# A change to a kernel

A Trainium2 kernel in raw Bass for eight cores. Each change is traced through the code before it is run; then its result is given, and at the end why.

## The inputs

The reference program's inputs, by name, type and shape, before any split over the cores:

~~~text
L0_attn_x: float32 [4, 2048, 2048]
L0_attn_wq: float32 [2048, 2048]
L0_attn_bq: float32 [2048]
L0_attn_wk: float32 [2048, 2048]
L0_attn_bk: float32 [2048]
L0_attn_wv: float32 [2048, 2048]
L0_attn_bv: float32 [2048]
L0_attn_gq: float32 [2048]
L0_attn_gk: float32 [2048]
L0_attn_w_mix: float32 [1, 5]
L0_attn_wo: float32 [2048, 2048]
L0_attn_bo: float32 [2048]
L0_ffn_w1: float32 [5632, 2048]
L0_ffn_w2: float32 [5632, 2048]
L0_ffn_w3: float32 [2048, 5632]
~~~

## The kernel

This version passes the check below. Parts that the changes do not touch are left out, as marked.

~~~python
import math
import numpy as np
import ml_dtypes
import concourse.bass as bass
import concourse.mybir as mybir
from concourse.bass_utils import run_bass_kernel_spmd
from contextlib import ExitStack
F32 = mybir.dt.float32
BF16 = mybir.dt.bfloat16
AX = mybir.AxisListType
ALU = mybir.AluOpType
ACT = mybir.ActivationFunctionType
L = 2048
DM = 2048
H = 16
HD = 128
HID = 5632
# ... lines 18 to 21 left out
EPS_FFN = 1e-8
CH_SHIFTS = [0, 1, 2, 4, 8]
def compute_seq_shifts(num_shifts, max_len=2048):
# ... lines 25 to 30 left out
    else:
        positive = sorted(set((max(1, round(math.exp(math.log(max_s) * i / (half - 1)))) for i in range(half))))
        while len(positive) < half:
# ... lines 34 to 40 left out
            if not new_vals:
                v = positive[-1] + 1
                while len(positive) + len(new_vals) < half and v <= max_s:
# ... lines 44 to 51 left out
SEQ_SHIFTS = compute_seq_shifts(16, 2048)
NS = len(SEQ_SHIFTS)
DUP = 48
# ... lines 55 to 60 stand in the diff
    for si, s in enumerate(SEQ_SHIFTS):
        for t in range(8):
            use.setdefault(((t - s) // 8, (t - s) % 8), []).append((si, t))
    out = []
    for o in sorted({o for o, _ in use}):
# ... lines 66 to 72 stand in the diff
            out.append((o, tps[base], [use[(o, tp)] for tp in tps[base:base + m]]))
            base += m
    return out
GROUPS = key_groups()
NG = len(GROUPS)
OFFS = sorted({g[0] for g in GROUPS})
def row_of(o):
    r = DUP + (o if o >= -DUP else o + 256)
    assert 0 <= r and r + 128 <= NW
# ... lines 82 to 92 left out
_c = 0
# ... lines 94 to 98 left out
NCH = _c
SWAPS = [S for S in range(1, 20) if STRIPS[S][3] != STRIPS[S - 1][3]]
NU = 8 * NSTRIP
NQ0 = 160
# ... lines 103 to 106 left out
S_OF = {(s[0], s[1], s[3]): i for i, s in enumerate(STRIPS)}
DV_N, AC_N, SQ_N = {}, {}, {}
for _u in range(NU):
# ... lines 110 to 119 left out
for _u in range(NU):
# ... lines 121 to 126 left out
def feed_table():
# ... lines 128 to 132 left out
    for tb in range(1, 8):
        for q in range(4):
            per.setdefault(tb - 1, []).append(("X", 0, tb, q))
    for tb in range(8):
        for q in range(4):
            per.setdefault(8 * SWAPS[0] - 7 + tb, []).append(("X", 1, tb, q))
    for S in range(1, NSTRIP):
# ... lines 140 to 142 left out
        for i in range(len(STRIPS[S][2])):
            if S <= 20:
                at = fu - 7 + i if i < 6 else fu - 1
            else:
                at = fu - 8 + i
            per.setdefault(at, []).append(("W", S, i))
    out = []
    for at in sorted(per):
# ... lines 151 to 153 left out
FEED = feed_table()
NF = len(FEED)
# ... lines 156 to 163 left out
PAIRS = [(gi, bi, si, t) for gi, g in enumerate(GROUPS) for bi, prs in enumerate(g[2]) for (si, t) in prs]
NP = len(PAIRS)
# ... lines 166 to 170 left out
    for _i in range(NP):
        if _st >= 1 and not by_dve(_i):
            PROD[(_st, _i)] = len(PROD)
GP = [0]
for _g in GROUPS:
    GP.append(GP[-1] + sum(len(x) for x in _g[2]))
RUNS = []
GR = [0]
# ... lines 179 to 181 left out
        for _i in range(0, len(_bt), 2):
# ... lines 183 to 187 left out
NR = len(RUNS)
assert sum(r[4] for r in RUNS) == NP
# ... lines 190 to 194 left out
SC_FROM = [8 * (max(S_OF[("K", st, 0)], S_OF[("K", st, 1)], S_OF[("Q", st, 0)]) + 1) + 1 for st in range(4)]
AV_FROM = [8 * (max(S_OF[("V", st, 0)], S_OF[("V", st, 1)]) + 1) + 1 for st in range(4)]
def make_plan():
# ... lines 198 to 206 left out
    while nu < NU:
# ... lines 208 to 254 left out
        if u is not None:
# ... lines 256 to 258 left out
    assert pos == len(BG) and not trq
    return slots, av_end
PLAN, AV_END = make_plan()
NSLOT = len(PLAN)
SLOT_OF = {s["u"]: v for v, s in enumerate(PLAN) if s["u"] is not None}
SM_SLOT = {}
for _v, _s in enumerate(PLAN):
    for _i in range(*_s["bg"]):
        if BG[_i][0] == "sma":
            SM_SLOT[BG[_i][1]] = _v
TR_N = {}
for _s in PLAN:
# ... lines 271 to 296 stand in the diff
FW_N = {f: i for i, f in enumerate(FW)}
GC = 4
def ap(t, off, dims, p0=0, np_=128):
    a = t.ap()
    return bass.AP(tensor=a.tensor, offset=a.offset + p0 * a.ap[0][0] + off,
                   ap=[[a.ap[0][0], np_]] + [list(d) for d in dims])
def dap(t_ap, off, dims):
    return bass.AP(tensor=t_ap.tensor, offset=off, ap=[list(d) for d in dims])
def build_nc(debug=False):
    nc = bass.Bass("TRN2", target_bir_lowering=False)
    ins = {}
    for nm, shp in [
# ... lines 309 to 311 left out
        ("bq", [DM]), ("bk", [DM]), ("bv", [DM]), ("bo", [DM]), ("gq", [DM]), ("gk", [DM]),
        ("wmix", [1, 5]), ("w1", [44, 128, 2048]), ("w2", [44, 128, 2048]), ("w3", [44, 128, 2048]),
        ("cid", [128, 128]), ("cones", [128, 128]),
    ]:
        ins[nm] = nc.dram_tensor(nm, shp, F32, kind="ExternalInput").ap()
    y_out = nc.dram_tensor("y", [8, 128, 2048], F32, kind="ExternalOutput").ap()
    k_h = nc.dram_tensor("k_h", [4, 8, NW, 512], F32).ap()
    v_h = nc.dram_tensor("v_h", [4, 8, NW, 512], F32).ap()
    rk_h = nc.dram_tensor("rk_h", [NW, 8], F32).ap()
    xs_h = nc.dram_tensor("xs_h", [2, 8, 128, 4096], BF16).ap()
    ao_h = nc.dram_tensor("ao_h", [2, 128, 4096], F32).ap()
    p_h = nc.dram_tensor("p_h", [4, 8, 128, 512], F32).ap()
# ... lines 324 to 326 left out
    def sb(name, cols, dt=F32, at=None):
        nb = cols * (2 if dt == BF16 else 4)
        if at is None:
            at = o[0]
            o[0] += (nb + 31) // 32 * 32
            assert o[0] <= top, name
        return nc.alloc_sbuf_tensor_at(name, [128, cols], dt, offset=at)
    ident = sb("ident", 128)
# ... lines 335 to 341 stand in the diff
    rr = sb("rr", 24)
    rt = sb("rt", 24)
    rkg = sb("rkg", len(OFFS) * 8)
    rmat = sb("rmat", 128)
    mx = sb("mx", 32)
    lnst = sb("lnst", 8 * 24, at=o_gacc)
    lnmv = sb("lnmv", 16, at=o_gacc + 8 * 24 * 4)
    lnrs = sb("lnrs", 16, at=o_gacc + 8 * 24 * 4 + 64)
    lnst2 = sb("lnst2", 8 * 24, at=o_gacc + 1024)
    lnmv2 = sb("lnmv2", 16, at=o_gacc + 1024 + 768)
    lnrs2 = sb("lnrs2", 16, at=o_gacc + 1024 + 768 + 64)
    xs = sb("xs", 32768, BF16)
    o_acc = o[0]
    acc = sb("acc", 16384)
    ab = [sb("ab0", 4096, at=o_acc), sb("ab1", 4096, at=o_acc + 49152)]
    kv = sb("kv", 6144, at=o_acc + 16384)
    cst = sb("cst", 2048, at=o_acc + 40960)
    o_w = o[0]
    ws = sb("ws", RW * 1024, BF16)
    o_stg = o[0]
    stg = sb("stg", 2048)
    ev = sb("ev", 1024)
    pad = sb("pad", 544)
    o_sc = o[0]
    sc = sb("sc", 2048)
    gam = sb("gam", 2048)
    fw = sb("fw", 4096, at=o_sc)
    q12 = [sb("q12_%d" % i, 2048, BF16, at=o_w + 2048 * s) for i, s in enumerate((10, 12, 16, 18))]
    qa = sb("qa", 1024, BF16, at=o_w + 2048 * 14)
# ... lines 371 to 376 stand in the diff
    pair = es.enter_context(nc.psum_tensor("pair", [128, 1024], F32))
    bank += [pair[:, 0:512], pair[:, 512:1024]]
# ... lines 379 to 384 stand in the diff
    pe_u = sem("pe_u")
    pe_w = sem("pe_w")
# ... lines 387 to 389 left out
    dv_q = sem("dv_q")
    k_st = [[sem("k_st%d%d" % (st, b)) for b in range(2)] for st in range(4)]
# ... lines 392 to 398 stand in the diff
    gam_ld = [sem("gam_ld%d" % i) for i in range(GB)]
# ... lines 400 to 406 stand in the diff
    dv_r = sem("dv_r")
    ac_r = sem("ac_r")
# ... lines 409 to 413 left out
    pe_tr = sem("pe_tr")
    ac_tr = sem("ac_tr")
    dv_tr = sem("dv_tr")
# ... lines 417 to 419 left out
    dv_xr = sem("dv_xr")
# ... lines 421 to 437 left out
    def wait_unit(e, u):
        e.wait_ge(pe_w if PU[u][0] == "w" else pe_u, PU[u][1])
# ... lines 440 to 442 left out
        elif u in DV_N:
# ... lines 444 to 449 left out
        kind, st, _, half, tb = unit(u)
# ... lines 451 to 472 left out
    def bank_of(u):
        return bank[bank_no(u)]
    def bank_before(u):
        return next((w for w in range(u - 1, max(u - 8, -1), -1) if bank_no(w) == bank_no(u)), None)
    def cst_ap(i, off=0, dims=None):
        dims = dims or [[1, 512]]
        return ap(cst, i * 512 + off, dims) if i < 4 else ap(sc, 1536 + off, dims)
    def xs_ap(tb, lo, j, n=1):
        return ap(xs, tb * 4096 + lo * 2048 + j * 128, [[1, 128 * n]])
    def w_ap(ci, lo):
# ... lines 483 to 490 stand in the diff
    def piece_dst(k, lo):
        f = FEED[k]
        if f[0] == "W":
# ... lines 494 to 505 stand in the diff
    Q_CNT = {st: 16 * (st + 1) for st in range(4)}
    BV_CNT = {0: 48, 1: 80, 2: 80, 3: 80}
# ... lines 508 to 511 left out
    def _(e):
# ... lines 513 to 517 left out
        def proj(u):
            kind, st, js, half, tb = unit(u)
            S = u // 8
            if bank_before(u) is not None:
                wait_evac(e, bank_before(u))
                if u == NL0:
                    e.wait_ge(dv_p, 4 * NP)
            bk = bank_of(u)
            if u >= NQ0:
                p = (u - NQ0) // 32
                need = max(TR_N[(s_, t_)] for s_ in PARTS[p] for t_ in range(8)) + 1
                if need > st_["tr"]:
                    e.wait_ge(dv_tr, need)
                    st_["tr"] = need
            n = len(js)
            for i, j in enumerate(js):
# ... lines 534 to 537 left out
                elif S in SWAPS and j == 0:
# ... lines 539 to 543 left out
                if tb == 7 and LASTW[S]:
                    m.then_inc(pe_w, 1)
                elif i == n - 1:
                    m.then_inc(pe_u, 1)
        def tr_ao(st, tb):
            n = TR_N[(st, tb)]
            if n == TR_BEFORE:
                e.wait_ge(dv_g, 2)
            elif n == 0:
# ... lines 553 to 569 stand in the diff
            for ds in range(4):
                n = NTR0 + 4 * tb + ds
                e.wait_ge(dv_tr, n - 1)
                for h in range(4):
                    m = e.transpose(bank[6 + n % 2][:, h * 128:(h + 1) * 128],
                                    ap(acc, ds * 4096 + tb * 512 + h * 128, [[1, 128]]), ident[:])
                m.then_inc(pe_tr, 1)
        XB = (2, 3)
        YB = (4, 5)
        def first(c, q):
            w, hf = q % 2, q // 2
            bk = bank[(YB if w else XB)[hf]]
            if c == 0:
                if w == 0:
                    e.wait_ge(dv_tr, NTR0 + 16 + 16 * hf)
                wait_evac(e, NU - 6 + ((YB if w else XB)[hf] - (NU - 6) % 6) % 6)
            elif w == 0:
                e.wait_ge(ac_sg, 2 * (c - 1) + hf + 1)
            else:
                e.wait_ge(dv_mu, 2 * (c - 1) + hf + 1)
            for j in range(16):
                if hf == 0 and j % 8 == 0:
                    e.wait_ge(dv_fq, FW_N[(w, c, j // 8)] + 1)
                qw = ap(q12[(2 * c + w) % 4], j * 128, [[1, 128]])
                e.matmul(bk, qw, ap(xs, hf * 16384 + j * 128, [[4096, 4], [1, 128]]),
                         start=(j == 0), stop=False)
                m = e.matmul(bk, qw, ap(xs, hf * 16384 + 2048 + j * 128, [[4096, 4], [1, 128]]),
# ... lines 597 to 599 left out
        def second(g):
            e.wait_ge(dv_fq, FW_N[(2, GC * g + GC - 1, 1)] + 1)
            for tb in range(8):
                if tb % 4 == 0:
                    e.wait_ge(dv_sl, 2 * (GC * g + GC - 1) + tb // 4 + 1)
                for ds in range(4):
                    n = g * 32 + tb * 4 + ds
                    bk = bank[G2[n % 4]]
                    if n >= 4:
# ... lines 609 to 615 stand in the diff
                                 ap(q3[c % 4], ds * 512, [[1, 512]]), start=(i == 0), stop=False)
                        m = e.matmul(bk, ap(sth[c % 5], 1024 + tb * 128, [[1, 128]]),
# ... lines 618 to 620 left out
        for v in range(NSLOT + 2):
            u = PLAN[v]["u"] if v < NSLOT else None
            if u is not None:
                proj(u)
            if v == NSLOT:
                first(0, 0)
            if v == NSLOT + 1:
                first(0, 1)
            if v == S_GAM:
# ... lines 630 to 636 stand in the diff
            tb = v - (NSLOT - 8) - 2
            if 0 <= tb < 8:
                tr_x2(tb)
# ... lines 640 to 645 stand in the diff
    @bl.vector
    def _(e):
        vs = {"p": 0}
        def self_p(val):
            if val > vs["p"]:
                e.wait_ge(dv_p, val)
                vs["p"] = val
        def evac(u):
# ... lines 654 to 656 left out
            if kind == "K":
# ... lines 658 to 662 left out
                e.tensor_tensor(eb, bk, cst_ap(t_), ALU.add).then_inc(dv_ev, 1)
            elif kind == "Q":
                wait_unit(e, u)
                wait_ev(e, u)
                if tb == 0:
                    for t_ in (1, 2, 3):
                        e.wait_ge(cst_ld[t_], Q_CNT[st])
                    if st >= 2:
                        e.wait_ge(dv_s, (st - 1) * NR)
                e.tensor_tensor(eb, bk, ap(cst, 512, [[1, 512]]), ALU.add).then_inc(dv_ev, 1)
                e.drain(fusable=True)
# ... lines 674 to 676 left out
                e.drain(fusable=True)
# ... lines 678 to 680 left out
                for ci in range(1, 5):
                    e.drain(fusable=True)
                    e.scalar_tensor_tensor(qm, ap(pad, 8 - CH_SHIFTS[ci], [[136, 4], [1, 128]]),
                                           wm[:, ci:ci + 1], qm, ALU.mult, ALU.add)
                e.drain(fusable=True)
                e.tensor_tensor(qm, qm, ap(cst, 1536, [[128, 4], [1, 128]]), ALU.mult).then_inc(dv_q, 1)
            elif u >= NL0:
# ... lines 688 to 692 left out
                e.tensor_tensor(acc_ap(ds, tb), bk, acc_ap(ds, tb), ALU.add).then_inc(dv_ev, 1)
                e.wait_ge(x_ld[u % 2], 16 * (i // 2 + 1))
                e.drain(fusable=True)
                e.tensor_tensor(acc_ap(ds, tb), acc_ap(ds, tb), eb, ALU.add).then_inc(dv_xr, 1)
                if tb == 0:
                    e.wait_ge(bo_ld, 16 * (ds + 1))
                e.drain(fusable=True)
# ... lines 700 to 706 stand in the diff
            e.tensor_tensor(xs_ap(tb, 1, j0, 4), bank[6 + n % 2], xs_ap(tb, 0, j0, 4),
# ... lines 708 to 714 stand in the diff
            if i == 0:
                e.wait_ge(dv_q, 8 * st + 8)
            if i == GR[gi]:
# ... lines 718 to 724 stand in the diff
        last_av = {}
        def attend(st, i):
            gi, bi, si, t = PAIRS[i]
            n = st * NP + i
            r = (4 + st) * NG + gi
# ... lines 730 to 734 left out
            if i == GP[gi]:
# ... lines 736 to 740 left out
            if (st, i) in PROD:
                k = PROD[(st, i)]
                e.wait_ge(ac_pr, k + 1)
                dst = ap(ab[st % 2], t * 512, [[1, 512]])
                e.tensor_tensor(dst, dst, bank[4 + k % 2], ALU.add).then_inc(dv_p, 1)
                return
# ... lines 747 to 753 stand in the diff
        def rmix():
            e.wait_ge(rk_ld, RK_CNT)
            e.wait_ge(ac_r, 1)
            e.tensor_scalar(rt[:, 0:8], rr[:, 16:24], SCALE, None, ALU.mult)
            e.drain(fusable=True)
            for si, s in enumerate(SEQ_SHIFTS):
                t0 = 0
                while t0 < 8:
                    of, tp = (t0 - s) // 8, (t0 - s) % 8
                    n = min(8 - t0, 8 - tp)
                    e.tensor_tensor(ap(rmat, t0 * 16 + si, [[16, n]]), rt[:, t0:t0 + n],
                                    ap(rkg, OFFS.index(of) * 8 + tp, [[1, n]]), ALU.mult)
                    t0 += n
        def soft_a(st):
            s3 = ap(sc, st * 512, [[64, 8], [16, 4], [1, 16]])
            e.drain(fusable=True)
            e.tensor_tensor(s3, s3, ap(rmat, 0, [[16, 8], [0, 4], [1, 16]]), ALU.mult)
            e.drain(fusable=True)
            s2 = ap(sc, st * 512, [[16, 32], [1, 16]])
            e.tensor_reduce(mx[:, 0:32], s2, AX.X, ALU.max)
            e.drain(fusable=True)
            e.tensor_tensor(s2, s2, ap(mx, 0, [[1, 32], [0, 16]]), ALU.subtract).then_inc(dv_sm, 1)
        def soft_b(st):
            s2 = ap(sc, st * 512, [[16, 32], [1, 16]])
            e.wait_ge(ac_ex, st + 1)
            e.drain(fusable=True)
            e.tensor_reduce(mx[:, 0:32], s2, AX.X, ALU.add)
            e.drain(fusable=True)
            e.reciprocal(mx[:, 0:32], mx[:, 0:32])
            e.drain(fusable=True)
            e.tensor_tensor(s2, s2, ap(mx, 0, [[1, 32], [0, 16]]), ALU.mult).then_inc(dv_sb, 1)
        def stats(tb, st_t, mv_t, rs_t, done):
            e.drain(fusable=True)
            for ds in range(4):
                e.bn_stats(st_t[:, tb * 24 + ds * 6: tb * 24 + ds * 6 + 6], acc_ap(ds, tb))
            e.drain(fusable=True)
            e.bn_aggr(mv_t[:, 2 * tb:2 * tb + 2], st_t[:, tb * 24:tb * 24 + 24])
            e.drain(fusable=True)
            e.tensor_scalar(rs_t[:, 2 * tb:2 * tb + 1], mv_t[:, 2 * tb + 1:2 * tb + 2], EPS_LN, None, ALU.add)
            e.drain(fusable=True)
            e.reciprocal(rs_t[:, 2 * tb:2 * tb + 1], rs_t[:, 2 * tb:2 * tb + 1]).then_inc(done, 1)
        def norm(tb, mv_t, rs_t, ready, done):
            e.wait_ge(ready, tb + 1)
            a4 = ap(acc, tb * 512, [[4096, 4], [1, 512]])
            e.drain(fusable=True)
            e.tensor_scalar(a4, a4, mv_t[:, 2 * tb:2 * tb + 1], rs_t[:, 2 * tb + 1:2 * tb + 2],
                            ALU.subtract, ALU.mult).then_inc(done, 1)
        def quant(f):
            w, c, h = FW[f]
            dst = ap((q12[(2 * c + w) % 4] if w < 2 else q3[c % 4]), h * 1024, [[1, 1024]])
            src = ap(fw, (f % 4) * 1024, [[1, 1024]])
            e.wait_ge(fw_ld[f % 4], 16 * (f // 4 + 1))
            if w < 2 and c >= 2:
                e.wait_ge(pe_g1, 4 * (c - 1))
            if w == 2 and c >= 4:
                e.wait_ge(pe_g2, 32 * (c // 4))
            if f == 0:
# ... lines 811 to 822 stand in the diff
            e.tensor_tensor(sig[hf][:, 0:512], sig[hf][:, 0:512], bank[(4, 5)[hf]], ALU.mult).then_inc(dv_mu, 1)
        def hid_low(c, hf):
            e.wait_ge(ac_sh, 2 * c + hf + 1)
            e.tensor_tensor(ap(sth[c % 5], 1024 + hf * 512, [[1, 512]]), sig[hf][:, 0:512],
                            ap(sth[c % 5], hf * 512, [[1, 512]]), ALU.subtract).then_inc(dv_sl, 1)
        def add2(g, tb):
            for ds in range(4):
# ... lines 830 to 833 left out
                e.tensor_tensor(acc_ap(ds, tb), bank[(0, 1, 6, 7)[n % 4]], acc_ap(ds, tb),
                                ALU.add).then_inc(dv_ad, 1)
# ... lines 836 to 838 left out
        for v in range(NSLOT + 3):
            pu = PLAN[v - 1]["u"] if 1 <= v <= NSLOT else None
            u = PLAN[v]["u"] if v < NSLOT else None
# ... lines 842 to 852 stand in the diff
            if 1 <= v <= NSLOT:
                for st, tb in PLAN[v - 1]["tr"]:
                    tr_low(TR_N[(st, tb)], tb, 4 * st)
            tb = v - (NSLOT - 8) - 3
            if 0 <= tb < 8:
                for ds in range(4):
                    tr_low(NTR0 + 4 * tb + ds, tb, 4 * ds)
            if u is not None:
                for k in FEEDS[u]:
                    low(k)
            tb = v - (NSLOT - 8) - 1
            if 0 <= tb < 8:
                stats(tb, lnst, lnmv, lnrs, dv_ln)
            if u is not None and NSLOT - 16 + 2 <= v < NSLOT - 16 + 6:
                quant(v - (NSLOT - 16 + 2))
            if v == S_SSQ:
                e.wait_ge(ac_sq, NKQ)
                e.tensor_reduce(rt[:, 0:24], ap(ssq, 0, [[4, 24], [1, 4]]), AX.X, ALU.add)
                e.drain(fusable=True)
                e.tensor_scalar(rt[:, 0:24], rt[:, 0:24], 1.0 / DM, EPS_RMS, ALU.mult, ALU.add)
                e.drain(fusable=True)
# ... lines 874 to 880 stand in the diff
                    if kind == "sc":
                        score(st, i)
                    elif kind == "av":
                        attend(st, i)
                    elif kind == "rmix":
                        e.wait_ge(dv_s, 4 * NR)
                        rmix()
                    elif kind == "sma":
                        soft_a(st)
                    elif kind == "smb":
                        soft_b(st)
        for c in range(44):
            if c + 1 < 44:
# ... lines 894 to 905 stand in the diff
                for tb in range(8):
                    add2(c // GC - 1, tb)
        quant(FW_N[(2, 43, 0)])
        quant(FW_N[(2, 43, 1)])
        for tb in range(8):
# ... lines 911 to 916 left out
    def _(e):
        def unit_work(u):
# ... lines 919 to 921 left out
            if kind in ("K", "Q"):
                e.wait_ge(dv_ev, DV_N[u])
                col = ((64 + tb * 4 + st) if kind == "Q" else (half * 32 + tb * 4 + st))
                if kind == "K":
                    e.dma_start(out=dap(k_h, ((st * 8 + tb) * NW + DUP + half * 128) * 512, [[512, 128], [1, 512]]),
                                in_=eb).then_inc(k_st[st][tb % 2], 16)
                    if half == 1:
                        e.dma_start(out=dap(k_h, (st * 8 + tb) * NW * 512, [[512, DUP], [1, 512]]),
                                    in_=ap(ev, (u % 2) * 512, [[1, 512]], 128 - DUP, DUP)).then_inc(k_st[st][tb % 2], 16)
                e.activation(bk, eb, ACT.Square, accum_out=ssq[:, col:col + 1]).then_inc(ac_sq, 1)
            elif u < NL0:
                wait_unit(e, u)
                wait_ev(e, u)
                e.activation(eb, bk, ACT.Copy).then_inc(ac_ev, 1)
                e.wait_ge(ac_ev, AC_N[u])
                if kind == "V":
                    dst = dap(v_h, ((st * 8 + tb) * NW + DUP + half * 128) * 512, [[512, 128], [1, 512]])
                    e.dma_start(out=dst, in_=eb).then_inc(v_st[st][tb % 2], 16)
                    if half == 1:
                        e.dma_start(out=dap(v_h, (st * 8 + tb) * NW * 512, [[512, DUP], [1, 512]]),
                                    in_=ap(ev, (u % 2) * 512, [[1, 512]], 128 - DUP, DUP)).then_inc(v_st[st][tb % 2], 16)
                else:
                    dst = dap(p_h, (st * 8 + tb) * 65536, [[512, 128], [1, 512]])
# ... lines 945 to 951 stand in the diff
                    e.wait_ge(pe_w, ci - RW + 1)
# ... lines 953 to 959 stand in the diff
                wait_unit(e, 152 + tb)
            e.activation(xs_ap(tb, 0, j0, 4), bank[6 + n % 2], ACT.Copy).then_inc(ac_tr, 1)
        def product(st, i):
# ... lines 963 to 976 stand in the diff
            e.wait_ge(ready, tb + 1)
            e.activation(rs_t[:, 2 * tb + 1:2 * tb + 2], rs_t[:, 2 * tb:2 * tb + 1], ACT.Sqrt).then_inc(done, 1)
        for k in FEEDS[-1]:
            high(k)
        for v in range(NSLOT + 3):
            pu = PLAN[v - 1]["u"] if 1 <= v <= NSLOT else None
            u = PLAN[v]["u"] if v < NSLOT else None
            if 1 <= v <= NSLOT:
                for st, tb in PLAN[v - 1]["tr"]:
                    tr_high(TR_N[(st, tb)], tb, 4 * st)
            tb = v - (NSLOT - 8) - 3
            if 0 <= tb < 8:
                for ds in range(4):
                    tr_high(NTR0 + 4 * tb + ds, tb, 4 * ds)
            if pu is not None:
# ... lines 992 to 1015 left out
            for g in GAM.get(v, []):
                e.wait_ge(gam_ld[g % GB], 16 * (g // GB + 1))
                gt = ap(gam, (g % GB) * 512, [[1, 512]])
                e.activation(gt, gt, ACT.Abs, accum_out=gacc[:, g:g + 1]).then_inc(ac_g, 1)
        for c in range(44):
            for hf in range(2):
                e.wait_ge(pe_g1, 4 * c + 2 * hf + 1)
                if c >= 1:
                    e.wait_ge(dv_sl, 2 * (c - 1) + hf + 1)
                elif hf == 0:
                    e.wait_ge(pe_w, NCH)
                    e.wait_ge(dv_bo, 32)
                e.activation(sig[hf][:, 0:512], bank[(2, 3)[hf]], ACT.Sigmoid).then_inc(ac_sg, 1)
                e.wait_ge(dv_mu, 2 * c + hf + 1)
                if c >= 5:
# ... lines 1031 to 1036 stand in the diff
    def _(e):
        for kvi in range(8):
            st = kvi % 4
            src = k_h if kvi < 4 else v_h
            for b in range(2):
                e.wait_ge((k_st if kvi < 4 else v_st)[st][b], 192)
# ... lines 1043 to 1061 stand in the diff
                w = ins[{"K": "wk", "Q": "wq", "V": "wv"}.get(kind, "wo")]
# ... lines 1063 to 1069 stand in the diff
        def x_out(half, tb):
            e.wait_ge(dv_lo, X_IDX[(half, tb, 3)] + 1)
            e.dma_start(out=dap(xs_h, (half * 8 + tb) * 524288, [[4096, 128], [1, 4096]]),
                        in_=ap(xs, tb * 4096, [[1, 4096]])).then_inc(x_sp[tb], 16)
        def x_back(S, tb):
            wait_unit(e, 8 * S - 8 + tb)
            e.wait_ge(x_sp[tb], 32)
            e.dma_start(out=ap(xs, tb * 4096, [[1, 4096]]),
                        in_=dap(xs_h, (STRIPS[S][3] * 8 + tb) * 524288, [[4096, 128], [1, 4096]])).then_inc(x_rl[tb], 16)
# ... lines 1079 to 1088 stand in the diff
            e.dma_start(out=ap(gam, (g % GB) * 512, [[1, 512]]),
                        in_=dap(ins[("w1", "w2", "w3")[g // 176]], ((g % 176) // 4) * 262144 + (g % 4) * 512,
                                [[2048, 128], [1, 512]])).then_inc(gam_ld[g % GB], 16)
        def xres(i):
            u = NL0 + i
            ds, tb = unit(u)[1], unit(u)[4]
            if i >= 2:
                e.wait_ge(dv_xr, i - 1)
            e.dma_start(out=ap(ev, (u % 2) * 512, [[1, 512]]),
                        in_=dap(ins["xn"], tb * 262144 + ds * 512, [[2048, 128], [1, 512]])).then_inc(x_ld[u % 2], 16)
        def bo_in(ds):
            if ds >= 1:
                e.wait_ge(dv_bo, 8 * ds)
            e.dma_start(out=pad[:, 0:512], in_=dap(ins["bo"], ds * 512, [[0, 128], [1, 512]])).then_inc(bo_ld, 16)
        def fw_in(f):
            w, c, h = FW[f]
            if f >= 4:
                e.wait_ge(dv_fq, f - 3)
# ... lines 1107 to 1113 stand in the diff
        e.dma_start(out=wm[:, 0:5], in_=dap(ins["wmix"], 0, [[0, 128], [1, 5]])).then_inc(c_ld, 16)
        for t_, nm in ((1, "bq"), (2, "gq"), (3, "gk")):
            tile_in(t_, nm, 0)
# ... lines 1117 to 1123 stand in the diff
        for v in range(NSLOT):
            u = PLAN[v]["u"]
            for st in range(2):
                if v == AV_END[st] + 1:
                    e.wait_ge(dv_p, (st + 1) * NP)
# ... lines 1129 to 1136 stand in the diff
                if u >= 1 and (u - 1) // 8 + 1 in SWAPS[1:]:
                    x_back((u - 1) // 8 + 1, (u - 1) % 8)
# ... lines 1139 to 1159 left out
                for k in FEEDS[u]:
                    if k + 4 < NF and u < NL0:
                        piece(k + 4)
            for g in GAM.get(v, []):
# ... lines 1164 to 1171 stand in the diff
            if u == NL0:
                for b in range(2):
                    e.wait_ge(p_st[b], 16 * (NL0 - NQ0) // 2)
                e.wait_ge(dv_p, 4 * NP)
                e.wait_ge(pe_tr, NTR0)
                for ds in range(4):
                    e.dma_start(out=ap(acc, ds * 4096, [[512, 8], [1, 512]]),
                                in_=dap(p_h, ds * 524288, [[512, 128], [65536, 8], [1, 512]])).then_inc(p_ld[ds], 16)
# ... lines 1180 to 1182 left out
            for k in (FEEDS[u] if u >= NL0 else ()):
                if k + 4 < NF:
                    piece(k + 4)
            if u == S_SSQ + 1:
# ... lines 1187 to 1191 left out
                for i, of in enumerate(OFFS):
                    e.dma_start(out=ap(rkg, i * 8, [[1, 8]]),
                                in_=dap(rk_h, row_of(of) * 8, [[8, 128], [1, 8]])).then_inc(rk_ld, 16)
            if u >= NL0:
                i = u - NL0
                if i == 12:
                    e.wait_ge(dv_g, 2)
                    for f in range(4):
                        fw_in(f)
                if i + 2 < 32:
# ... lines 1202 to 1209 stand in the diff
                        in_=ap(acc, tb * 512, [[4096, 4], [1, 512]])).then_inc(y_st, 16)
        e.wait_ge(y_st, 128)
# ... lines 1212 to 1268 left out
~~~

## The check

Each version is built for the chip and then run in the instruction-level simulator with its race detector on. The run must end, and the outputs must be finite and agree with the reference within bounds. A version can fail by a data race, a semaphore race, a deadlock, NaN or inf, wrong values, a read of memory that it has not written, or a refusal by the build. The simulator fills memory that was never written with NaN and refuses most reads of bytes that still belong to an earlier tile.

## Change 1, to the kernel above

~~~diff
--- before.py
+++ after.py
@@ -55,6 +55,8 @@
 NW = DUP + 256
 NST = 4
 RW = 22
+KVN, KVB = 3, 4
+NSTG = 12
 PARTS = [(0, 1), (2, 3)]
 def key_groups():
     use = {}
@@ -66,7 +68,7 @@
         tps = sorted(tp for oo, tp in use if oo == o)
         n = len(tps)
         assert tps == list(range(tps[0], tps[0] + n))
-        k = -(-n // 4)
+        k = -(-n // KVB)
         base = 0
         for i in range(k):
             m = (n - base + (k - i) - 1) // (k - i)
@@ -271,26 +273,34 @@
     for _k in _s["tr"]:
         TR_N[_k] = len(TR_N)
 NTR0 = len(TR_N)
-GT = 528
 GB = 4
+G3 = 24
+GT = 352 + 4 * G3
+GF = 2 * (44 - G3)
+GSTEP = 4
 GAM = {}
 _g = 0
-for _v in range(2, NSLOT - 34):
-    _busy = PLAN[_v]["u"] is not None and sum(1 for f in FEED if f[4] == PLAN[_v]["u"]) >= 8
-    for _i in range(0 if _busy else 4):
+for _v in range(2, NSLOT - 20):
+    _u = PLAN[_v]["u"]
+    _busy = _u is not None and sum(1 for f in FEED if f[4] == _u) >= 8
+    for _i in range(0 if _busy else 4 if _v < SC_FROM[0] else 2 if _v < NQ0 else 3):
         if _g < GT:
             GAM.setdefault(_v, []).append(_g)
             _g += 1
 assert _g == GT
 S_GAM = max(max(GAM), SM_SLOT[3]) + 1
+assert S_GAM + 2 < NSLOT - 14
 TR_BEFORE = sum(len(_s["tr"]) for _s in PLAN[:S_GAM])
 AO = [k for _s in PLAN for k in _s["tr"] if k[0] < 2]
 AO_N = {k: i for i, k in enumerate(AO)}
+AB = 3
 FW = [(w, 0, h) for w in (0, 1) for h in (0, 1)]
 for _c in range(44):
     if _c + 1 < 44:
         FW += [(w, _c + 1, h) for w in (0, 1) for h in (0, 1)]
-    if _c >= 1:
+    if _c == GSTEP:
+        FW += [(2, c, h) for c in range(GSTEP) for h in (0, 1)]
+    elif _c > GSTEP:
         FW += [(2, _c - 1, h) for h in (0, 1)]
 FW += [(2, 43, h) for h in (0, 1)]
 PROD_AT = {k: p for p, k in PROD.items()}
@@ -335,7 +345,7 @@
     ones = sb("ones", 128)
     wm = sb("wm", 8)
     o_gacc = o[0]
-    gacc = sb("gacc", GT)
+    gacc = sb("gacc", 528)
     gcol = sb("gcol", 4)
     th = sb("th", 8)
     ssq = sb("ssq", 96)
@@ -371,6 +381,7 @@
     sig = [sb("sig0", 512, at=o_w + 2048 * 15), pad]
     sth = [sb("sth%d" % i, 2048, BF16, at=o_w + 4096 * i) for i in range(5)]
     assert o_stg == o_w + RW * 2048
+    gam2 = sb("gam2", 4096, at=o_w + 2048 * 20)
     q3 = [sb("q3_%d" % i, 2048, BF16, at=o_w + 2048 * 20 + 4096 * i) for i in range(4)]
     es = ExitStack()
     bank = [es.enter_context(nc.psum_tensor("bank%d" % i, [128, 512], F32))[:] for i in range(6)]
@@ -379,6 +390,7 @@
     def sem(name):
         return es.enter_context(nc.semaphore(name))
     c_ld = sem("c_ld")
+    stg0_ld = [sem("stg0_ld%d" % i) for i in range(NSTG)]
     stg_ld = [sem("stg_ld%d" % i) for i in range(4)]
     ac_hi = sem("ac_hi")
     dv_lo = sem("dv_lo")
@@ -392,7 +404,7 @@
     v_st = [[sem("v_st%d%d" % (st, b)) for b in range(2)] for st in range(4)]
     p_st = [sem("p_st%d" % b) for b in range(2)]
     cst_ld = [sem("cst_ld%d" % i) for i in range(5)]
-    kv_ld = [sem("kv_ld%d" % i) for i in range(3)]
+    kv_ld = [sem("kv_ld%d" % i) for i in range(KVN)]
     dv_s = sem("dv_s")
     ac_pr = sem("ac_pr")
     dv_p = sem("dv_p")
@@ -400,7 +412,9 @@
     x_sp = [sem("x_sp%d" % i) for i in range(8)]
     x_rl = [sem("x_rl%d" % i) for i in range(8)]
     ao_st = [sem("ao_st%d" % i) for i in range(2)]
-    ao_ld = [sem("ao_ld%d" % i) for i in range(GB)]
+    ao_ld = [sem("ao_ld%d" % i) for i in range(AB)]
+    g2_ld = [sem("g2_ld%d" % i) for i in range(4)]
+    ac_g2 = sem("ac_g2")
     ac_g = sem("ac_g")
     dv_g = sem("dv_g")
     pe_g = sem("pe_g")
@@ -483,8 +497,15 @@
         return ap(ws, ((ci + 10 - NCH) % RW) * 1024 + lo * 512, [[1, 512]])
     def acc_ap(ds, tb):
         return ap(acc, ds * 4096 + tb * 512, [[1, 512]])
-    def feeds_of(u):
-        return [k for k in range(NF) if FEED[k][4] == u]
+    def stg_ap(k):
+        return ap(kv, k * 512, [[1, 512]]) if k < NSTG else ap(stg, (k % 4) * 512, [[1, 512]])
+    def wait_stg(e, k):
+        if k < NSTG:
+            e.wait_ge(stg0_ld[k], 16)
+        else:
+            e.wait_ge(stg_ld[k % 4], 16 * ((k - NSTG) // 4 + 1))
+    def ao_ap(k, off, n):
+        return ap(cst, (k % AB) * 512 + off, [[1, n]]) if k % AB < 2 else pad[:, off:off + n]
     FEEDS = {u: [] for u in range(-1, NU)}
     for k in range(NF):
         FEEDS[FEED[k][4]].append(k)
@@ -494,12 +515,12 @@
             return w_ap(CB[f[1]] + f[2], lo)
         return xs_ap(f[2], lo, 4 * f[3], 4)
     KV_CNT = {}
-    kvn = [0, 0, 0]
+    kvn = [0] * KVN
     for kvi in range(8):
         for gi, g in enumerate(GROUPS):
             r = kvi * NG + gi
-            kvn[r % 3] += 16
-            KV_CNT[r] = kvn[r % 3]
+            kvn[r % KVN] += 16
+            KV_CNT[r] = kvn[r % KVN]
     K_CST = {S: (0 if STRIPS[S][1] % 2 == 0 else 4) for S in range(12) if STRIPS[S][0] == "K"}
     Q_S = [S_OF[("Q", st, 0)] for st in range(4)]
     K_CNT = {0: (0, 16), 1: (4, 16), 2: (0, 32), 3: (4, 32)}
@@ -553,17 +574,16 @@
                 e.wait_ge(dv_s, 4 * NR)
             if st < 2:
                 k = AO_N[(st, tb)]
-                src, off = gam, (k % GB) * 512
-                e.wait_ge(ao_ld[k % GB], 16 * (k // GB + 1))
+                e.wait_ge(ao_ld[k % AB], 16 * (k // AB + 1))
             else:
-                src, off = ab[st % 2], tb * 512
                 if tb == 0:
                     e.wait_ge(dv_p, (st + 1) * NP)
             if n >= 2:
                 e.wait_ge(dv_tr, n - 1)
             for h in range(4):
                 m = e.transpose(bank[6 + n % 2][:, h * 128:(h + 1) * 128],
-                                ap(src, off + h * 128, [[1, 128]]), ident[:])
+                                ao_ap(AO_N[(st, tb)], h * 128, 128) if st < 2
+                                else ap(ab[st % 2], tb * 512 + h * 128, [[1, 128]]), ident[:])
             m.then_inc(pe_tr, 1)
         def tr_x2(tb):
             e.wait_ge(dv_x2, tb + 1)
@@ -609,7 +629,7 @@
                         e.wait_ge(dv_ad, n - 3)
                     elif n == 0:
                         e.wait_ge(dv_ev, NKQ + 32)
-                        e.wait_ge(dv_tr, NTR0 + 32)
+                        e.wait_ge(dv_g, 4)
                     for i in range(GC):
                         c = GC * g + i
                         e.matmul(bk, ap(sth[c % 5], tb * 128, [[1, 128]]),
@@ -630,7 +650,7 @@
                 e.wait_ge(dv_g, 1)
                 if TR_BEFORE:
                     e.wait_ge(dv_tr, TR_BEFORE)
-                e.matmul(bank[6][:, 0:3], ones[:], gcol[:, 0:3], start=True, stop=True).then_inc(pe_g, 1)
+                e.matmul(bank[6][:, 0:2], ones[:], gcol[:, 0:2], start=True, stop=True).then_inc(pe_g, 1)
             if v < NSLOT:
                 for st, tb in PLAN[v]["tr"]:
                     tr_ao(st, tb)
@@ -640,6 +660,9 @@
         for c in range(44):
             for q in range(2 if c == 0 else 0, 4):
                 first(c, q)
+                if c == GSTEP and q == 1:
+                    e.wait_ge(dv_g, 3)
+                    e.matmul(bank[6][:, 0:1], ones[:], gcol[:, 2:3], start=True, stop=True).then_inc(pe_g, 1)
             if c % GC == 0 and c > 0:
                 second(c // GC - 1)
         second(44 // GC - 1)
@@ -700,7 +723,7 @@
                 e.tensor_tensor(acc_ap(ds, tb), acc_ap(ds, tb), pad[:, 0:512], ALU.add).then_inc(dv_bo, 1)
         def low(k):
             e.wait_ge(ac_hi, k + 1)
-            e.tensor_tensor(piece_dst(k, 1), ap(stg, (k % 4) * 512, [[1, 512]]), piece_dst(k, 0),
+            e.tensor_tensor(piece_dst(k, 1), stg_ap(k), piece_dst(k, 0),
                             ALU.subtract).then_inc(dv_lo, 1)
         def tr_low(n, tb, j0):
             e.wait_ge(ac_tr, n + 1)
@@ -708,7 +731,7 @@
                             ALU.subtract).then_inc(dv_tr, 1)
         def kv_wait(kvi, gi):
             r = kvi * NG + gi
-            e.wait_ge(kv_ld[r % 3], KV_CNT[r])
+            e.wait_ge(kv_ld[r % KVN], KV_CNT[r])
         def score(st, i):
             gi, b0, si, t0, n = RUNS[i]
             r = st * NG + gi
@@ -718,7 +741,7 @@
                 kv_wait(st, gi)
             e.drain(fusable=True)
             e.tensor_tensor(pair[:, 0:512 * n], ap(ab[st % 2], t0 * 512, [[1, 512 * n]]),
-                            ap(kv, (r % 3) * 2048 + b0 * 512, [[1, 512 * n]]), ALU.mult)
+                            ap(kv, (r % KVN) * KVB * 512 + b0 * 512, [[1, 512 * n]]), ALU.mult)
             e.drain(fusable=True)
             e.tensor_reduce(ap(sc, st * 512 + t0 * 64 + si, [[64, n], [16, 4]]),
                             ap(pair, 0, [[512, n], [128, 4], [1, 128]]), AX.X, ALU.add).then_inc(dv_s, 1)
@@ -747,7 +770,7 @@
             for h in range(4):
                 dst = ap(ab[st % 2], t * 512 + h * 128, [[1, 128]])
                 m = e.scalar_tensor_tensor(
-                    dst, ap(kv, (r % 3) * 2048 + bi * 512 + h * 128, [[1, 128]]),
+                    dst, ap(kv, (r % KVN) * KVB * 512 + bi * 512 + h * 128, [[1, 128]]),
                     ap(sc, st * 512 + (t * 4 + h) * 16 + si, [[1, 1]]),
                     ap(cst, st * 512 + h * 128, [[1, 128]]) if fresh else dst, ALU.mult, ALU.add)
             m.then_inc(dv_p, 1)
@@ -811,12 +834,16 @@
                 e.wait_ge(pe_w, CB[NSTRIP - 2])
             if w == 0 and c == 1 and h == 0:
                 e.wait_ge(pe_w, NCH)
-            if w == 2 and c == 0 and h == 0:
-                e.wait_ge(dv_xr, 32)
             e.drain(fusable=True)
             e.tensor_scalar(qa[:], src, th[:, 4 + w:5 + w], None, ALU.is_lt)
             e.drain(fusable=True)
             e.scalar_tensor_tensor(dst, src, th[:, w:w + 1], qa[:], ALU.is_gt, ALU.subtract).then_inc(dv_fq, 1)
+        def thresholds(w0, n, step):
+            e.wait_ge(pe_g, step)
+            e.tensor_scalar(gcol[:, w0:w0 + n], bank[6][:, 0:n], 1.0 / (HID * DM), EPS_FFN, ALU.mult, ALU.add)
+            e.drain(fusable=True)
+            e.tensor_scalar(th[:, w0:w0 + n], gcol[:, w0:w0 + n], 0.5, None, ALU.mult)
+            e.tensor_scalar(th[:, 4 + w0:4 + w0 + n], gcol[:, w0:w0 + n], -0.5, None, ALU.mult).then_inc(dv_g, 1)
         def gate(c, hf):
             e.wait_ge(ac_sg, 2 * c + hf + 1)
             e.wait_ge(pe_g1, 4 * c + 2 * hf + 2)
@@ -842,11 +869,7 @@
             if pu is not None:
                 evac(pu)
             if v == S_GAM + 1:
-                e.wait_ge(pe_g, 1)
-                e.tensor_scalar(gcol[:, 0:3], bank[6][:, 0:3], 1.0 / (HID * DM), EPS_FFN, ALU.mult, ALU.add)
-                e.drain(fusable=True)
-                e.tensor_scalar(th[:, 0:3], gcol[:, 0:3], 0.5, None, ALU.mult)
-                e.tensor_scalar(th[:, 4:7], gcol[:, 0:3], -0.5, None, ALU.mult).then_inc(dv_g, 1)
+                thresholds(0, 2, 1)
             tb = v - (NSLOT - 8) - 2
             if 0 <= tb < 8:
                 norm(tb, lnmv, lnrs, ac_ln, dv_x2)
@@ -874,7 +897,7 @@
                 e.reciprocal(rt[:, 0:24], rt[:, 0:24]).then_inc(dv_r, 1)
             if v == S_GAM:
                 e.wait_ge(ac_g, GT)
-                e.tensor_reduce(gcol[:, 0:3], ap(gacc, 0, [[176, 3], [1, 176]]), AX.X, ALU.add).then_inc(dv_g, 1)
+                e.tensor_reduce(gcol[:, 0:2], ap(gacc, 0, [[176, 2], [1, 176]]), AX.X, ALU.add).then_inc(dv_g, 1)
             if v < NSLOT:
                 for b in range(*PLAN[v]["bg"]):
                     kind, st, i, _ = BG[b]
@@ -894,12 +917,21 @@
                 for w in (0, 1):
                     for h in (0, 1):
                         quant(FW_N[(w, c + 1, h)])
+            if c == GSTEP:
+                e.wait_ge(ac_g2, GF)
+                e.tensor_reduce(gcol[:, 2:3], gacc[:, 352:GT + GF], AX.X, ALU.add).then_inc(dv_g, 1)
             gate(c, 0)
-            if c >= 1:
+            if c == GSTEP:
+                thresholds(2, 1, 2)
+            if c > GSTEP:
                 quant(FW_N[(2, c - 1, 0)])
             hid_low(c, 0)
-            if c >= 1:
+            if c > GSTEP:
                 quant(FW_N[(2, c - 1, 1)])
+            if c == GSTEP:
+                for i in range(GSTEP):
+                    quant(FW_N[(2, i, 0)])
+                    quant(FW_N[(2, i, 1)])
             gate(c, 1)
             hid_low(c, 1)
             if c % GC == 0 and c > 0:
@@ -945,7 +977,7 @@
                     e.dma_start(out=dst, in_=eb).then_inc(p_st[tb % 2], 16)
         def high(k):
             f = FEED[k]
-            e.wait_ge(stg_ld[k % 4], 16 * (k // 4 + 1))
+            wait_stg(e, k)
             if f[0] == "W":
                 ci = CB[f[1]] + f[2]
                 if ci >= RW:
@@ -953,7 +985,7 @@
             elif f[1] == 1:
                 wait_unit(e, 8 * SWAPS[0] - 8 + f[2])
                 e.wait_ge(x_sp[f[2]], 16)
-            e.activation(piece_dst(k, 0), ap(stg, (k % 4) * 512, [[1, 512]]), ACT.Copy).then_inc(ac_hi, 1)
+            e.activation(piece_dst(k, 0), stg_ap(k), ACT.Copy).then_inc(ac_hi, 1)
         def tr_high(n, tb, j0):
             e.wait_ge(pe_tr, n + 1)
             if n < NTR0:
@@ -963,14 +995,14 @@
             gi, bi, si, t = PAIRS[i]
             k = PROD[(st, i)]
             r = (4 + st) * NG + gi
-            e.wait_ge(kv_ld[r % 3], KV_CNT[r])
+            e.wait_ge(kv_ld[r % KVN], KV_CNT[r])
             e.wait_ge(dv_sb, st + 1)
             if k >= 2:
                 kst, ki = PROD_AT[k - 2]
                 e.wait_ge(dv_p, kst * NP + ki + 1)
             for h in range(4):
                 m = e.activation(bank[4 + k % 2][:, h * 128:(h + 1) * 128],
-                                 ap(kv, (r % 3) * 2048 + bi * 512 + h * 128, [[1, 128]]), ACT.Copy,
+                                 ap(kv, (r % KVN) * KVB * 512 + bi * 512 + h * 128, [[1, 128]]), ACT.Copy,
                                  scale=ap(sc, st * 512 + (t * 4 + h) * 16 + si, [[1, 1]]))
             m.then_inc(ac_pr, 1)
         def root(tb, rs_t, ready, done):
@@ -1031,6 +1063,11 @@
                     e.wait_ge(pe_g2, 32 * ((c - 5) // GC + 1))
                 e.activation(ap(sth[c % 5], hf * 512, [[1, 512]]), sig[hf][:, 0:512],
                              ACT.Copy).then_inc(ac_sh, 1)
+                if c < GSTEP:
+                    for i in range(GF * (2 * c + hf) // (2 * GSTEP), GF * (2 * c + hf + 1) // (2 * GSTEP)):
+                        e.wait_ge(g2_ld[i % 4], 16 * (i // 4 + 1))
+                        gt = ap(gam2, (i % 4) * 1024, [[1, 1024]])
+                        e.activation(gt, gt, ACT.Abs, accum_out=gacc[:, GT + i:GT + i + 1]).then_inc(ac_g2, 1)
         for tb in range(8):
             root(tb, lnrs2, dv_l2, ac_l2)
     @bl.gpsimd
@@ -1043,19 +1080,20 @@
             for gi, (of, tp0, blocks) in enumerate(GROUPS):
                 r = kvi * NG + gi
                 nb = len(blocks)
-                if r >= 3:
-                    if r - 3 < 4 * NG:
-                        e.wait_ge(dv_s, ((r - 3) // NG) * NR + GR[(r - 3) % NG + 1])
+                if r >= KVN:
+                    b = r - KVN
+                    if b < 4 * NG:
+                        e.wait_ge(dv_s, (b // NG) * NR + GR[b % NG + 1])
                     else:
-                        e.wait_ge(dv_p, ((r - 3) // NG - 4) * NP + GP[(r - 3) % NG + 1])
-                e.dma_start(out=ap(kv, (r % 3) * 2048, [[512, nb], [1, 512]]),
+                        e.wait_ge(dv_p, (b // NG - 4) * NP + GP[b % NG + 1])
+                e.dma_start(out=ap(kv, (r % KVN) * KVB * 512, [[512, nb], [1, 512]]),
                             in_=dap(src, ((st * 8 + tp0) * NW + row_of(of)) * 512,
-                                    [[512, 128], [NW * 512, nb], [1, 512]])).then_inc(kv_ld[r % 3], 16)
+                                    [[512, 128], [NW * 512, nb], [1, 512]])).then_inc(kv_ld[r % KVN], 16)
     @bl.sync
     def _(e):
         def piece(k):
             f = FEED[k]
-            if k >= 4:
+            if k >= NSTG + 4:
                 e.wait_ge(dv_lo, k - 3)
             if f[0] == "W":
                 kind, st, js, _ = STRIPS[f[1]]
@@ -1063,7 +1101,7 @@
                 src = dap(w, (st * 16 + js[f[2]]) * 65536, [[512, 128], [1, 512]])
             else:
                 src = dap(ins["xT"], (f[1] * 8 + f[2]) * 262144 + f[3] * 512, [[2048, 128], [1, 512]])
-            e.dma_start(out=ap(stg, (k % 4) * 512, [[1, 512]]), in_=src).then_inc(stg_ld[k % 4], 16)
+            e.dma_start(out=stg_ap(k), in_=src).then_inc(stg0_ld[k] if k < NSTG else stg_ld[k % 4], 16)
         def tile_in(dst_t, name, st):
             e.dma_start(out=cst_ap(dst_t),
                         in_=dap(ins[name], st * 512, [[0, 128], [1, 512]])).then_inc(cst_ld[dst_t], 16)
@@ -1079,10 +1117,19 @@
         def ao_in(k):
             st, tb = AO[k]
             e.wait_ge(ao_st[st], 16)
-            if k >= GB:
-                e.wait_ge(pe_tr, TR_N[AO[k - GB]] + 1)
-            e.dma_start(out=ap(gam, (k % GB) * 512, [[1, 512]]),
-                        in_=dap(ao_h, st * 524288 + tb * 512, [[4096, 128], [1, 512]])).then_inc(ao_ld[k % GB], 16)
+            if k >= AB:
+                e.wait_ge(pe_tr, TR_N[AO[k - AB]] + 1)
+            e.dma_start(out=ao_ap(k, 0, 512),
+                        in_=dap(ao_h, st * 524288 + tb * 512, [[4096, 128], [1, 512]])).then_inc(ao_ld[k % AB], 16)
+        def g2_in(i):
+            if i == 0:
+                e.wait_ge(pe_w, NCH)
+                e.wait_ge(dv_xr, 32)
+            if i >= 4:
+                e.wait_ge(ac_g2, i - 3)
+            e.dma_start(out=ap(gam2, (i % 4) * 1024, [[1, 1024]]),
+                        in_=dap(ins["w3"], (G3 + i // 2) * 262144 + (i % 2) * 1024,
+                                [[2048, 128], [1, 1024]])).then_inc(g2_ld[i % 4], 16)
         def gam_in(g):
             if g >= GB:
                 e.wait_ge(ac_g, g - GB + 1)
@@ -1107,7 +1154,7 @@
             e.dma_start(out=ap(fw, (f % 4) * 1024, [[1, 1024]]),
                         in_=dap(ins[("w1", "w2", "w3")[w]], c * 262144 + h * 1024,
                                 [[2048, 128], [1, 1024]])).then_inc(fw_ld[f % 4], 16)
-        for k in range(4):
+        for k in range(NSTG + 4):
             piece(k)
         e.dma_start(out=ident[:], in_=ins["cid"]).then_inc(c_ld, 16)
         e.dma_start(out=ones[:], in_=ins["cones"]).then_inc(c_ld, 16)
@@ -1117,7 +1164,7 @@
         tile_in(0, "bk", 0)
         tile_in(4, "bk", 1)
         for k in FEEDS[-1]:
-            if k + 4 < NF:
+            if NSTG + 4 <= k + 4 < NF:
                 piece(k + 4)
         for g in range(GB):
             gam_in(g)
@@ -1129,8 +1176,7 @@
                     e.dma_start(out=dap(ao_h, st * 524288, [[4096, 128], [1, 4096]]),
                                 in_=ap(ab[st], 0, [[1, 4096]])).then_inc(ao_st[st], 16)
             if v == AV_END[1] + 1:
-                e.wait_ge(ac_g, GT)
-                for k in range(GB):
+                for k in range(AB):
                     ao_in(k)
             if u is not None:
                 S, tb = u // 8, u % 8
@@ -1164,8 +1210,8 @@
                 if g + GB < GT:
                     gam_in(g + GB)
             for k in PLAN[v]["tr"]:
-                if k[0] < 2 and AO_N[k] + GB < len(AO):
-                    ao_in(AO_N[k] + GB)
+                if k[0] < 2 and AO_N[k] + AB < len(AO):
+                    ao_in(AO_N[k] + AB)
             if u is None:
                 continue
             S, tb = u // 8, u % 8
@@ -1202,8 +1248,14 @@
                     xres(i + 2)
                 if tb == 7 and st_next(u) is not None:
                     bo_in(st_next(u))
-        for f in range(4, len(FW)):
-            fw_in(f)
+        f = 4
+        for c in range(44):
+            while f < len(FW) and (c == 43 or f < FW_N[(0, c + 1, 0)] + 4):
+                fw_in(f)
+                f += 1
+            if c < GSTEP:
+                for i in range(GF * c // GSTEP, GF * (c + 1) // GSTEP):
+                    g2_in(i)
         for tb in range(8):
             e.wait_ge(dv_y, tb + 1)
             e.dma_start(out=dap(y_out, tb * 262144, [[2048, 128], [512, 4], [1, 512]]),
~~~

### Trace

1. Hunks in order.
 - Constants `KVN, KVB = 3, 4` and `NSTG = 12`; `key_groups` divides by `KVB`.
 - `GT` becomes 352+96 = 448, `G3 = 24`, `GF = 40`, `GSTEP = 4`; the GAM slots are re-spread; `AB = 3`; the FW order changes.
 - `gacc` is fixed at 528 columns; `gam2` is placed over `q3`.
 - New semaphores: `stg0_ld` (12), `g2_ld` (4), `ac_g2`; `ao_ld` shrinks to 3.
 - `stg_ap`, `wait_stg`, `ao_ap` are new; `feeds_of` is removed.
 - `tr_ao` reads `cst`/`pad` instead of `gam`.
 - In `second`, the `dv_tr` wait becomes `dv_g` 4. The mean matmul is split in two, both on bank 6.
 - DVE: `thresholds`, a delayed w3 reduce, w3 quants batched at c=4, the `dv_xr` wait dropped.
 - ACT: Abs over `gam2` for c<4.
 - Sync: 16 initial pieces, `ao_in` without the `ac_g` wait, `g2_in`, and a reordered `fw_in` tail.

2. KV ring. The old code has `% 3`, `* 2048` and `n // 4`; the new has KVN=3 and KVB*512 = 2048. Slots, counts and the `r - 3` waits are numerically the same.

3. Staging in `kv`. Pieces 0..11 fill 12*512 = 6144 columns, exactly `kv`. For k=12, `12 % 4` is slot 0 and `wait_stg` asks 16*((0)//4+1) = 16; k=15 is slot 3, 16; k=16 asks 32. `piece(16)` waits `dv_lo` 13, so low(12) has left slot 0.
 Is any piece issued twice? The pre-loop guard `NSTG + 4 <= k + 4` skips k<12. The main loop's `piece(k + 4)` has no such guard, so FEEDS[-1] must hold at least 12 entries. The lines that fill entry -1 are left out. A strip's source is `(st * 16 + js[i])`, and X comes as four quarters of four j's, which fits 16 W plus 4 X = 20 at -1. Nothing printed contradicts this.

4. Do the first gpsimd loads overwrite staged pieces? They wait for `k_st[0][b]` at 192, which is 8 K stores (128) plus 4 DUP stores (64). Those stores follow `dv_ev`, whose evacuation waits on matmuls fed by the pieces; DVE also runs low(k) of FEEDS[-1] earlier in its own queue. low(k) waits `ac_hi`, so ACT's read is finished as well. Closed by the 192 wait.

5. `ao_ap`: k%3 of 0 and 1 go to cst columns 0..511 and 512..1023, and 2 goes to `pad[:, 0:512]`. Who still reads those? attend(st) reads `cst` at st*512 as bias, so slots 0 and 1 belong to st 0 and 1. `ao_in` starts at AV_END[1]+1, after sync's `e.wait_ge(dv_p, (st + 1) * NP)` with st=1. The Q evacuation's `pad` and cst reads precede every score (`dv_q, 8 * st + 8`), and rmix waits `dv_s` 4*NR before any attend. All are older than `dv_p` 2*NP.
 After that, acc is loaded over cst only at NL0, behind `e.wait_ge(pe_tr, NTR0)`. The first `bo_in` is not printed; three lines are left out after that wait and the loop of acc loads behind it. Later `bo_in` calls come later still.
 Reuse: ao_in(3) waits `pe_tr` for AO[0]. PE waits `ao_ld[k % 3]` at 16*(k//3+1). Counts agree.

6. Dropped `ac_g, GT` at AV_END[1]+1. It protected `gam` from ao loads, and ao no longer goes there. `fw` overlaps `sc` and `gam`; its loads at i==12 wait `dv_g` 2, reached after DVE's `ac_g` GT, and `dv_p` 4*NP was awaited at NL0.

7. Late GAM slots: is there a cycle? The last slot is at most NSLOT-21, so S_GAM from GAM is at most NSLOT-20. Sync at NL0+12 (about NSLOT-20) waits `dv_g` 2, which DVE gives at S_GAM+1, at the latest NSLOT-19, straight after evac(NL0+12). That evacuation needs xres(12), issued at i=10; xres(14) comes later and is not yet needed.
 For u>=NL0, gam_in precedes `piece(k + 4)`, so ACT must not need more than four pieces in one such slot; `at = fu - 8 + i` spreads those feeds one per unit for each strip. If S_GAM lies after all tr_ao, tr_x2 waits `dv_x2`, which DVE issues after thresholds by `assert S_GAM + 2 < NSLOT - 14`.

8. gacc aliasing. w3's first part is in columns 352..447, bytes 1408..1791, and must live until c=4. `lnst`, `lnmv`, `lnrs` end at byte 896, column 224. `lnst2` starts at byte 1024 and does cover those columns, but it belongs to the second norm, whose root call stands after the 44-chunk loop. Columns 448..487 fit 528. The first reduce takes `[[176, 2], [1, 176]]`, finished before lnst writes by the same assert.

9. gam2 is 16384 bytes at o_w+40960, ending at o_w+57344, where `pad` begins. It covers ws slots 20 and 21, stg (8192) and ev (4096). g2_in(0) waits `pe_w` NCH and `dv_xr` 32; `dv_xr` is on the op that reads `eb`, and the final matmuls stand behind the lows that read stg. That also stands in for quant's dropped wait, since DVE waits `ac_g2` 40 before writing q3.

10. Run g2. At c=0 sync issues fw 4..7, then g2 0..9; g2_in(9) waits `ac_g2` 6, so ACT must finish i=5 at hf=1. DVE has fw 4..7, PE has chunk 0, so it moves. c=1: fw 8..11, g2 10..19. c=3: fw 16..19, g2 30..39; g2_in(39) waits 36, met by i=35, the first of ACT's last five. `g2_ld[i % 4]` asks 16*(i//4+1): 160 for i=39. Source rows 24..43 complete w3, since the first part covered 0..23.

11. FW order: 0..3, then c=1..5 through 23, then w3 chunks 0..3 as 24..31, chunk 6 as 32..35, (2,4) as 36, 37. DVE at c=4 runs quant(5), then 24..31 after hid_low; at c=5 quant(6) and (2,4). Same order. Sync at c=4 goes to 23, at c=5 to 35; fw_in(24) waits `dv_fq` 21. Chunk 4's q3 waits `pe_g2` 32, second(0), before which add2(0) is queued only behind c=4 work.

12. Does c=4 lock up? DVE quant(5) needs `pe_g1` 16, chunks 0..3; then `ac_g2` 40, ACT's c=3 work; the reduce gives `dv_g` 3. PE after first(4,1) waits 3 and gives `pe_g` 2. gate(4,0) needs `ac_sg` 9 and `pe_g1` 18, both supplied before PE's block. thresholds(2,1,2) gives `dv_g` 4, and second(0) follows.
 Bank 6 at the matmul: first(0,2) already waited `dv_tr` NTR0+32, so the transposes' readers are gone. second(0) writes bank 6 only after `dv_g` 4, later than the DVE read in the same queue. Bank 7 is covered by that same `dv_tr` wait. The matmul is fp32 into PSUM, one column, its own start and stop.

13. th columns 2 and 6 are written before quant(24), which drains first. Columns 0, 1, 4, 5 are set at S_GAM+1. Semaphores grow by 16; the Trainium skill gives 256 per NeuronCore, and the printed lists stay well below.

14. Weighing. No fault was met. The riskiest new access is gam2's DMA over ws, stg and ev, closed by `pe_w` NCH with `dv_xr` 32; next is the ao load into `pad`, closed by `dv_p` 2*NP. Residual doubt lies in left-out lines: the FEEDS[-1] length and unseen users of `feeds_of`. The forecast is that the version should pass.

Verdict before the run: it passes the check (chance of passing: 82 in 100).

### Result

The version passed the check. It also gave the right result on a Trainium2 chip.

## Why change 1 passed

A near version deadlocked:

~~~text
DeadlockException: Deadlock detected!
simulate(): machine quiescent with 5 timeline(s) still parked — deadlock:
  Core 0: DVE waits for ACT, ACT waits for DVE.
  Core 0: DVE is stuck at I-25230 (EventSemaphore, just before kernel.py:922): ac_g2 (Sem183) is 30 and must be >= 40. ACT I-32031 (Activation, kernel.py:1070) would add 1, but comes 3 instructions after I-32028, where ACT is stuck; 9 more instructions would add to it.
[cut]
~~~

From that version to this one:

~~~diff
--- before.py
+++ after.py
@@ -661,7 +661,7 @@
             for q in range(2 if c == 0 else 0, 4):
                 first(c, q)
-            if c == GSTEP - 1:
-                e.wait_ge(dv_g, 3)
-                e.matmul(bank[6][:, 0:1], ones[:], gcol[:, 2:3], start=True, stop=True).then_inc(pe_g, 1)
+                if c == GSTEP and q == 1:
+                    e.wait_ge(dv_g, 3)
+                    e.matmul(bank[6][:, 0:1], ones[:], gcol[:, 2:3], start=True, stop=True).then_inc(pe_g, 1)
             if c % GC == 0 and c > 0:
                 second(c // GC - 1)
@@ -918,10 +918,10 @@
                     for h in (0, 1):
                         quant(FW_N[(w, c + 1, h)])
-            if c == GSTEP - 1:
+            if c == GSTEP:
                 e.wait_ge(ac_g2, GF)
                 e.tensor_reduce(gcol[:, 2:3], gacc[:, 352:GT + GF], AX.X, ALU.add).then_inc(dv_g, 1)
+            gate(c, 0)
             if c == GSTEP:
                 thresholds(2, 1, 2)
-            gate(c, 0)
             if c > GSTEP:
                 quant(FW_N[(2, c - 1, 0)])
~~~

The place most easily broken is DVE's wait for the forty w3 sums, `e.wait_ge(ac_g2, GF)`. ACT makes them only after its chunk work: in each half it first runs `e.wait_ge(dv_mu, 2 * c + hf + 1)`, and DVE raises `dv_mu` in `gate`. With GF = 40 and GSTEP = 4, each half adds five sums, so chunks 0 to 2 give 30 and chunk 3 gives the last ten.

The near version tested `c == GSTEP - 1` and waited for 40 ahead of `gate(3, 0)`. ACT's chunk 3 needs `dv_mu` 7 from that very gate. The message matches: `ac_g2` "is 30 and must be >= 40"; the blocked Activation I-32031 and "9 more instructions" are the missing ten. The message does not name ACT's wait at I-32028, but in the code the `dv_mu` wait stands three instructions before the first sum, with the Copy and the `g2_ld` wait between them.

Here the line is `if c == GSTEP:`. Both gates of chunk 3 are then already ahead in DVE's queue, so ACT gets `dv_mu` 7 and 8 and reaches 40 without anything from chunk 4. The rule is the code's: a wait placed in an in-order queue must not precede the instruction whose increment its own producer needs.

The trace in hindsight. The forecast was right. Step 12 decided it: it placed `ac_g2` 40 as "ACT's c=3 work", behind a DVE wait at chunk 4. It did not say that this work needs `dv_mu` 7 and 8 from chunk 3's gates, the link that the near version broke, and step 14 ranked the gam2 load as riskiest instead.

No conclusion proves false here. Step 5's "precede every score" is too wide: the Q evacuations of st 2 and 3 wait for `dv_s` at `(st - 1) * NR`, so they follow earlier scores. They still precede the scores of their own st, and with them rmix and every attend, which is all that the step needs. Step 3 guessed the length of `FEEDS[-1]`; step 4 placed its `low` calls, and step 5 the first `bo_in`, on left-out lines. The pass settles these doubts for the simulated run, and the chip run gave the right result too.

To carry over. When work is spread over another engine's loop trips and a full-count wait is added in the consumer's loop, find the producer's last trip and check that every increment it needs from the consumer, directly or through other engines, stands before the new wait in the consumer's queue.
